# A change to a kernel

A Trainium2 kernel in Tile. Each change is traced through the code before it is run; then its result is given, and at the end why.

## The kernel

This version passes the check below. Parts that the changes do not touch are left out, as marked.

~~~python
from contextlib import ExitStack
import concourse.bass as bass
import concourse.tile as tile
from concourse import mybir
from concourse.masks import make_identity, make_upper_triangular
from concourse._compat import with_exitstack
F32 = mybir.dt.float32
BF16 = mybir.dt.bfloat16
I32 = mybir.dt.int32
U32 = mybir.dt.uint32
AF = mybir.ActivationFunctionType
ALU = mybir.AluOpType
AX = mybir.AxisListType
ET = mybir.EngineType
PSUM = bass.MemoryType.PSUM
@with_exitstack
def xattn_ffn(
    ctx: ExitStack,
    tc: tile.TileContext,
    x, ctx_in, ln1_g, ln1_b, ln2_g, ln2_b, Wq, bq, Wk, bk, Wv, bv, Wo, bo,
    ws1, bs1, ws2, bs2, We1, Be1, We2, Be2, Wr, br, out,
):
    nc = tc.nc
    P = 128
    EPS = 1e-5
    B, L1, D1 = x.shape
    L2, D2 = ctx_in.shape[1], ctx_in.shape[2]
    E = Wq.shape[1]
    NE, _, INTER = We1.shape
    NG = NE + 1
    KTOP = 3
    T = B * L1
    NT = T // P
    TPB = 4
    BLOCKS = [range(s, min(s + TPB, NT)) for s in range(0, NT, TPB)]
    C2 = D2 - P
    DA = D2 + 1
    CH = [(s, min(P, L2 - s)) for s in range(0, L2, P)]
    NCH = len(CH)
    GB = 4
    SC = float(E) ** -0.5
    NS = (KTOP * T + (P - 1) * NE) // P
    NU, NA, EB = 92, 54, 3
    NONE = float(1 << 20)
    WARM = 12
    CODE, IX, GT, XW = D1, D1 + 1, D1 + 4, D1 + 7
# ... lines 47 to 49 left out
    const = ctx.enter_context(tc.tile_pool(name="const", bufs=1))
    ps = ctx.enter_context(tc.tile_pool(name="ps", bufs=4, space=PSUM))
    dram = ctx.enter_context(tc.tile_pool(name="dram", bufs=1, space=bass.MemoryType.DRAM))
    xs_d = dram.tile([NE * T + P, XW], F32, tag="xs_d", name="xs_d")
    y_d = dram.tile([KTOP * T + NS * P, D1], F32, tag="y_d", name="y_d")
    shp = ctx.enter_context(tc.tile_pool(name="shp", bufs=2))
    in_order = ExitStack()
    in_order.enter_context(tc.manual_schedule(engines={ET.PE, ET.DVE, ET.Activation, ET.Pool, ET.SP}))
    pool = nc.gpsimd
    att_ctx = ExitStack()
    att = att_ctx.enter_context(tc.tile_pool(name="att", bufs=1))
    small = att_ctx.enter_context(tc.tile_pool(name="small", bufs=4))
    work = att_ctx.enter_context(tc.tile_pool(name="work", bufs=2))
    def ps_t(name):
        return ps.tile([P, 512], F32, tag="tp", name=name)
    def ps_m(name):
        return ps.tile([P, 512], F32, tag="mm", name=name)
    w2r = const.tile([P, NE, 2 * D1], F32, tag="w2r", name="w2r")
    w2v = We2.rearrange("e (p c) d -> p e (c d)", c=2)
    assert E <= D1 and D1 <= 2 * P
    free_e = [NE]
    def prep_t(n, cols):
        free_e[0] -= 1
        return w2r[:, free_e[0], : n * cols].rearrange("p (n c) -> p n c", n=n)
    def load_w(t_, w, eng):
        rows = w.shape[0]
        n = (rows + P - 1) // P
        if rows % P == 0:
            eng.dma_start(t_, w.rearrange("(c p) e -> p c e", p=P))
        else:
            for c in range(n):
                m = min(P, rows - c * P)
                eng.dma_start(t_[:m, c, :], w[c * P : c * P + m, :])
    ident = const.tile([P, P], F32, tag="ident", name="ident")
    make_identity(nc, ident)
    vrows = prep_t(1, D1)[:, 0, :]
    pool.memset(vrows[:8, :], 0.0)
    wq_sb, wk_sb, wv_sb, wo_sb = (prep_t(2, E) for _ in range(4))
    load_w(wq_sb, Wq, nc.sync)
    load_w(wk_sb, Wk, nc.sync)
    G1, B1, G2, B2, BQ, BK, BV = range(7)
    for r, v in enumerate((ln1_g, ln1_b, ln2_g, ln2_b, bq, bk, bv)):
        eng = pool if r == BV else nc.sync
        eng.dma_start(vrows[r : r + 1, : v.shape[0]], v[None, :])
    for i in range(WARM):
        nc.tensor.matmul(ps_t(f"warm{i}")[:, :P], ident, ident, start=True, stop=True)
    ZB = 3 * GB - 1
    zring = [att.tile([P, NCH, DA], F32, tag=f"z{q}", name=f"z{q}") for q in range(ZB)]
    for z in zring:
        pool.memset(z[:, :, D2:DA], 1.0)
    ztile = {}
    def load_ctx(b):
        z = zring[b % ZB]
        full = sum(1 for _, n in CH if n == P)
        nc.sync.dma_start(
            z[:, :full, :D2], ctx_in[b, : full * P, :].rearrange("(c p) d -> p c d", p=P)
        )
        for c in range(full, NCH):
            s, n = CH[c]
            nc.sync.dma_start(z[:n, c, :D2], ctx_in[b, s : s + n, :])
        ztile[b] = z
    xb = [
        const.tile([P, len(tiles), D1], F32, tag=f"x{k}", name=f"x{k}") for k, tiles in enumerate(BLOCKS)
    ]
    def load_x(t, n):
        k, j = divmod(t, TPB)
        nc.sync.dma_start(
            xb[k][:, j : j + n, :], xf[t * P : (t + n) * P, :].rearrange("(t p) d -> p t d", p=P)
        )
# ... lines 119 to 126 left out
    load_w(wv_sb, Wv, nc.sync)
    load_w(wo_sb, Wo, nc.sync)
    bo_t = prep_t(2, D1).rearrange("p n c -> p (n c)")
    nc.sync.dma_start(bo_t[:1, :D1], bo[None, :])
    pool.memset(bo_t[:1, D1 : D1 + 1], 1.0)
    pool.memset(bo_t[:1, D1 + 1 : D1 + C2], 0.0)
    pool.memset(bo_t[:1, D1 + C2 : D1 + C2 + 1], 1.0)
    last_row = bo_t[:1, D1 + 1 : D1 + 1 + C2]
    wr_sb = const.tile([P, 2, NE], F32, tag="wr", name="wr")
    br_bc = const.tile([P, NE], F32, tag="br", name="br_bc")
    b1r = const.tile([NG, INTER], F32, tag="b1r", name="b1r")
    b2 = const.tile([P, D1], F32, tag="b2", name="b2")
    ws1_sb = const.tile([P, 2, INTER], F32, tag="ws1", name="ws1_sb")
    ws2_sb = const.tile([P, 2, D1], F32, tag="ws2", name="ws2_sb")
    def load_router():
        nc.sync.dma_start(wr_sb, Wr.rearrange("(p c) e -> p c e", c=2))
        nc.sync.dma_start(br_bc, br[None, :].to_broadcast([P, NE]))
    def load_biases():
        nc.sync.dma_start(b1r[:NE, :], Be1)
        nc.sync.dma_start(b1r[NE:NG, :], bs1[None, :])
        for j in range(TPB):
            nc.sync.dma_start(b2[j * NG : j * NG + NE, :], Be2)
            nc.sync.dma_start(b2[j * NG + NE : (j + 1) * NG, :], bs2[None, :])
    def load_shared():
        nc.sync.dma_start(ws1_sb, ws1.rearrange("(p c) f -> p c f", c=2))
        nc.sync.dma_start(ws2_sb, ws2.rearrange("(p c) d -> p c d", c=2))
    def stats(src, dst, name):
        st = small.tile([P, 6], F32, tag="st", name=f"st_{name}")
        p = src.shape[0]
        nc.vector.bn_stats(st[:p, :], src)
        nc.vector.bn_aggr(dst, st[:p, :])
    GC = GB * NCH
    mhalf = att.tile([P, GC], F32, tag="mhalf", name="mhalf")
    pool.memset(mhalf, -0.5)
    def small_t(n, tag, name, bufs=3):
        return small.tile([P, n], F32, tag=tag, name=f"{tag}_{name}", bufs=bufs)
    def rough(v, n, tag, name):
        y = small_t(n, f"{tag}y", name)
        pool.tensor_tensor(y, v, mhalf[:, :n], ALU.pow)
        return y
    def newton(r, y, v, n, tag, name):
        s = small_t(n, f"{tag}s", name)
        if n == 1:
            nc.vector.tensor_scalar(s, y, y, v, ALU.mult, ALU.mult)
        else:
            nc.vector.tensor_tensor(s, y, y, ALU.mult)
            nc.vector.tensor_tensor(s, s, v, ALU.mult)
        nc.vector.scalar_tensor_tensor(r, s, 3.0, y, ALU.subtract, ALU.mult, reverse0=True)
    def normalise(dst, src, mv, r):
        nc.vector.tensor_scalar(dst, src, mv, r, ALU.subtract, ALU.mult)
    EDGES = [0, 1, 2, 4, 6, *range(8, B, GB), B]
    CG = [range(*e) for e in zip(EDGES, EDGES[1:])]
    CGOF = {b: (g, i) for g, bs in enumerate(CG) for i, b in enumerate(bs)}
    mvc = [att.tile([P, GC, 2], F32, tag=f"mvc{q}", name=f"mvc{q}") for q in range(3)]
    for m_ in mvc:
        pool.memset(m_, 1.0)
    vc, yc, rc, bc = {}, {}, {}, {}
    def ctx_stats(b):
        g, i = CGOF[b]
        st = small.tile([P, NCH, 6], F32, tag="stc", name=f"stc_{b}")
        for c, (_, n) in enumerate(CH):
            nc.vector.bn_stats(st[:n, c, :], ztile[b][:n, c, :D2])
        for c, (_, n) in enumerate(CH):
            nc.vector.bn_aggr(mvc[g % 3][:n, i * NCH + c, :], st[:n, c, :])
        if i + 1 == len(CG[g]):
            n = len(CG[g]) * NCH
            vc[g] = small_t(n, f"cv{n}", f"c{g}")
            pool.tensor_scalar(vc[g], mvc[g % 3][:, :n, 1], EPS, 4.0, ALU.add, ALU.mult)
    def ctx_rough(g):
        n = len(CG[g]) * NCH
        yc[g] = rough(vc[g], n, f"c{n}", f"c{g}")
    def ctx_rstd(g):
        n = len(CG[g]) * NCH
        rc[g] = small_t(n, f"cr{n}", f"c{g}")
        newton(rc[g], yc.pop(g), vc.pop(g), n, f"c{n}", f"c{g}")
        bc[g] = small_t(n, f"cb{n}", f"c{g}")
        nc.vector.scalar_tensor_tensor(bc[g], mvc[g % 3][:, :n, 0], -1.0, rc[g], ALU.mult, ALU.mult)
    XEDGES = [0, 2, 4, 6, 8, 12, 16, 20, NT]
    XG = [range(*e) for e in zip(XEDGES, XEDGES[1:])]
    mv1 = att.tile([P, NT, 2], F32, tag="mv1", name="mv1")
    r1 = att.tile([P, NT], F32, tag="r1", name="r1")
    b1x = att.tile([P, NT], F32, tag="b1x", name="b1x")
    yx = {}
    def token_stats(t):
        k, j = divmod(t, TPB)
        stats(xb[k][:, j, :], mv1[:, t, :], f"x{t}")
    def token_rough(g):
        n, ts = len(XG[g]), slice(XG[g][0], XG[g][-1] + 1)
        v = small_t(n, f"xv{n}", f"x{g}", 1)
        pool.tensor_scalar(v, mv1[:, ts, 1], 4.0 * (1.0 + EPS), 4.0 * EPS * EPS, ALU.mult, ALU.add)
        yx[g] = v, rough(v, n, f"x{n}", f"x{g}")
    def token_rstd(g):
        n, ts = len(XG[g]), slice(XG[g][0], XG[g][-1] + 1)
        v, y = yx.pop(g)
        newton(r1[:, ts], y, v, n, f"x{n}", f"x{g}")
        nc.vector.scalar_tensor_tensor(b1x[:, ts], mv1[:, ts, 0], -1.0, r1[:, ts], ALU.mult, ALU.mult)
    vcol = att.tile([P, 2, 8], F32, tag="vcol", name="vcol")
    g1s = att.tile([P, 2], F32, tag="g1s", name="g1s")
    def vectors():
        pt = ps_t("pv")
        for c in range(2):
            nc.tensor.transpose(pt[:, 8 * c : 8 * c + 8], vrows[:8, c * P : (c + 1) * P], ident[:8, :8])
        nc.vector.tensor_copy(vcol.rearrange("p c v -> p (c v)"), pt[:, :16])
        nc.vector.tensor_scalar(g1s, vcol[:, :, G1], SC, None, ALU.mult)
    KD1 = [(c, P) for c in range(D1 // P)]
    KD2 = [(0, P), (1, C2)]
    NEC = E // P
    AUG = [(0, 1, P), (1, 1 + P, C2)]
    def transposed(w_sb, kd, dst, name):
        rows = sum(m for _, m in kd)
        for ec in range(NEC):
            pt = ps_t(f"pt_{name}{ec}")
            for c, m in kd:
                nc.tensor.transpose(
                    pt[:, c * P : c * P + m], w_sb[:m, c, ec * P : (ec + 1) * P], ident[:m, :m]
                )
            nc.scalar.copy(dst[:, ec, :rows], pt[:, :rows])
    def with_gains(w_sb, dst):
        for c, m in KD2:
            nc.vector.tensor_scalar(dst[:m, c, :], w_sb[:m, c, :], vcol[:m, c, G2 : G2 + 1], None, ALU.mult)
    def without_first(w_sb, dst, name):
        for ec in range(NEC):
            pt = ps_t(f"pt_{name}{ec}")
            for c, m in KD2:
                nc.tensor.transpose(
                    pt[:, c * P : c * P + m], w_sb[:m, c, ec * P : (ec + 1) * P], ident[:m, :m]
                )
            nc.vector.tensor_copy(dst[:, ec, :1], pt[:, :1])
            nc.vector.tensor_scalar(dst[:, ec, 1:D2], pt[:, 1:D2], dst[:, ec, :1], None, ALU.subtract)
    def bias_cols(w_sb, kd, ln_b, bias, dst, name):
        for ec in range(NEC):
            pb = ps_m(f"{name}{ec}")
            for c, m in kd:
                nc.tensor.matmul(
                    pb[:, :1], w_sb[:m, c, ec * P : (ec + 1) * P], vcol[:m, c, ln_b : ln_b + 1],
                    start=(c == 0), stop=(c == len(kd) - 1),
                )
            nc.vector.tensor_tensor(dst(ec), pb[:, :1], vcol[:, ec, bias : bias + 1], ALU.add)
    wqT, wkT, wvT = (prep_t(NEC, n) for n in (D1, DA, DA))
    wkg, wvg = (prep_t(2, E) for _ in range(2))
    bqc = att.tile([P, NEC], F32, tag="bqc", name="bqc")
    m_sb = att.tile([P, 2, DA], F32, tag="m", name="m_sb")
    c_sb = att.tile([P, 2], F32, tag="c", name="c_sb")
    wvo = att.tile([P, 2, D1 + 1], F32, tag="wvo", name="wvo")
    qk = const.tile([P, 2, T], F32, tag="qk", name="qk")
    def fold_scores():
        for c in range(2):
            pm = ps_m(f"pm{c}")
            for ec in range(NEC):
                nc.tensor.matmul(
                    pm[:, :DA], wqT[:, ec, c * P : (c + 1) * P], wkT[:, ec, :],
                    start=(ec == 0), stop=(ec == NEC - 1),
                )
            nc.scalar.activation(m_sb[:, c, :], pm[:, :DA], AF.Copy, scale=g1s[:, c : c + 1])
        for c, s, m in AUG:
            pc = ps_m(f"pc{c}")
            for ec in range(NEC):
                nc.tensor.matmul(
                    pc[:m, :1], wkT[:, ec, s : s + m], bqc[:, ec : ec + 1],
                    start=(ec == 0), stop=(ec == NEC - 1),
                )
            nc.vector.tensor_scalar(c_sb[:m, c : c + 1], pc[:m, :1], SC, None, ALU.mult)
    def fold_values():
        pw = ps_m("pw0")
        for ec in range(NEC):
            nc.tensor.matmul(
                pw[:, :D1], wvT[:, ec, 1 : 1 + P], wo_sb[:, ec, :], start=(ec == 0), stop=(ec == NEC - 1)
            )
        nc.scalar.copy(wvo[:, 0, :D1], pw[:, :D1])
        pw = ps_m("pw1")
        for h in range(2):
            half = pw[h * C2 : (h + 1) * C2, :]
            nc.tensor.matmul(half[:, : D1 + 1], last_row, bo_t[:1, : D1 + 1], start=True, stop=False)
            for ec in range(NEC):
                nc.tensor.matmul(
                    half[:, :D1], wvT[:, ec, 1 + P : DA], wo_sb[:, ec, :], start=False, stop=(ec == NEC - 1)
                )
        nc.scalar.copy(wvo[:, 1, :], pw[:, : D1 + 1])
    b1c = const.tile([P, 2, NG], F32, tag="b1c", name="b1c")
    def shared_biases():
        for c in range(2):
            pt = ps_t(f"pb{c}")
            nc.tensor.transpose(pt[:, :NG], b1r[:, c::2], ident[:NG, :NG])
            nc.vector.tensor_copy(b1c[:, c, :], pt[:, :NG])
    def iota_t(shape, name, pattern, base=0, mult=0, pool=const):
        t_ = pool.tile(shape, F32, tag=name, name=name)
        nc.gpsimd.iota(
            t_, pattern=pattern, base=base, channel_multiplier=mult, allow_small_or_imprecise_dtypes=True
        )
        return t_
    pool.memset(wvo, 0.0)
    iota_u = const.tile([P, NE], U32, tag="iota_u", name="iota_u")
    pool.iota(iota_u, pattern=[[1, NE]], base=0, channel_multiplier=0)
    iota_p = iota_t([P, 1], "iota_p", [[0, 1]], mult=1)
    codes = iota_t([P, NT], "codes", [[KTOP * P, NT]], mult=KTOP)
    ecap = iota_t([P, NE], "ecap", [[T, NE]])
    tri = prep_t(1, P)[:, 0, :]
    make_upper_triangular(nc, tri, 1.0, diag=False)
    before = const.tile([P, P], BF16, tag="before", name="before")
    pool.tensor_copy(before, tri)
    ones = const.tile([P, P], BF16, tag="ones", name="ones")
    pool.memset(ones, 1.0)
    GM = 4
    iota0 = iota_t([P, NE], "iota0", [[1, NE]])
    iota1 = iota_t([P, NE], "iota1", [[1, NE]], base=NE)
    item = iota_t([P, 1], "item", [[0, 1]], mult=P)
    dump = iota_t([P, P], "dump", [[P, P]], base=KTOP * T, mult=1)
    transposed(wq_sb, KD1, wqT, "q")
    ctx_stats(0)
    ctx_rough(0)
    vectors()
    with_gains(wk_sb, wkg)
    for t in XG[0]:
        token_stats(t)
    token_rough(0)
    bias_cols(wq_sb, KD1, B1, BQ, lambda ec: bqc[:, ec : ec + 1], "bqc")
    bias_cols(wk_sb, KD2, B2, BK, lambda ec: wkT[:, ec, D2:DA], "bkc")
    without_first(wkg, wkT, "k")
    ctx_rstd(0)
    token_rstd(0)
    kk = iota_t([P, GM, KTOP], "kk", [[0, GM], [1, KTOP]])
    one, oh, onesf = (
        const.tile([P, n], F32, tag=name, name=name) for name, n in (("one", 2 * NE), ("oh", NG), ("onesf", P))
    )
    for t_ in (one, onesf):
        pool.memset(t_, 1.0)
    pool.memset(oh, 0.0)
    mv2 = const.tile([P, NT, 2], F32, tag="mv2", name="mv2")
    r2 = const.tile([P, NT, 3], F32, tag="r2", name="r2")
    def residual_factors(ts):
        pool.tensor_scalar(r2[:, ts, 1], r2[:, ts, 0], 1.0, None, ALU.add)
        pool.tensor_tensor(r2[:, ts, 2], r2[:, ts, 0], mv2[:, ts, 0], ALU.mult)
        pool.tensor_scalar(r2[:, ts, 2], r2[:, ts, 2], -1.0, None, ALU.mult)
    zT, zx = {}, {}
    def token_norm(t):
        k, j = divmod(t, TPB)
        zx[t] = work.tile([P, D1], F32, tag="zx", name=f"zx_{t}")
        nc.scalar.activation(
            zx[t], xb[k][:, j, :], AF.Identity, bias=b1x[:, t : t + 1], scale=r1[:, t : t + 1]
        )
    def token_transpose(t):
        pt = ps_t(f"px_{t}")
        z = zx.pop(t)
        for c in range(2):
            nc.tensor.transpose(pt[:, c * P : (c + 1) * P], z[:, c * P : (c + 1) * P], ident)
        zT[t] = work.tile([P, 2, P], F32, tag="zT", name=f"zT_{t}")
        nc.scalar.copy(zT[t].rearrange("p c q -> p (c q)"), pt[:, : 2 * P])
    def token_project(t):
        z = zT.pop(t)
        pq = ps_m(f"pq_{t}")
        for c, s, m in AUG:
            for d in range(2):
                nc.tensor.matmul(
                    pq[:m, c * P : (c + 1) * P], m_sb[:, d, s : s + m], z[:, d, :], start=(d == 0), stop=(d == 1)
                )
        for c, s, m in AUG:
            nc.scalar.activation(
                qk[:m, c, t * P : (t + 1) * P], pq[:m, c * P : (c + 1) * P], AF.Identity,
                bias=c_sb[:m, c : c + 1],
            )
    RING = 6 * P
    cT = att.tile([P, 2, RING], F32, tag="cT", name="cT")
    zTr, att_e, att_eT = {}, {}, {}
    FULL = sum(1 for _, n in CH if n == P)
    def ctx_normalise(b):
        g, i = CGOF[b]
        z = ztile[b]
        for c, (_, n) in enumerate(CH):
            u = i * NCH + c
            zc, rs = z[:n, c, :D2], rc[g][:n, u : u + 1]
            if c == NCH - 1:
                nc.scalar.activation(zc, zc, AF.Identity, bias=bc[g][:n, u : u + 1], scale=rs)
            else:
                normalise(zc, zc, mvc[g % 3][:n, u, 0:1], rs)
    def ctx_transpose(b):
        z = ztile[b]
        z2T = work.tile([P, 2, L2], F32, tag="z2T", name=f"z2T_{b}")
        for a, s, m in AUG:
            pt = ps_t(f"pz_{b}_{a}")
            for c, (ks, n) in enumerate(CH):
                nc.tensor.transpose(pt[:m, ks : ks + n], z[:n, c, s : s + m], ident[:n, :n])
            nc.scalar.copy(z2T[:m, a, :], pt[:m, :L2])
        zTr[b] = z2T
    def scores(b):
        z2T = zTr.pop(b)
        pss = ps_m(f"pss_{b}")
        for a, _, m in AUG:
            nc.tensor.matmul(
                pss[:L1, :L2], qk[:m, a, b * L1 : (b + 1) * L1], z2T[:m, a, :],
                start=(a == 0), stop=(a == 1),
            )
        nm = small.tile([P, 1], F32, tag="nm", name=f"nm_{b}")
        nc.vector.tensor_reduce(nm[:L1, :], pss[:L1, :L2], AX.X, ALU.max, negate=True)
        att_e[b] = pss, nm
    def exponentials(b):
        pss, nm = att_e[b]
        ex = work.tile([P, L2], F32, tag="ex", name=f"ex_{b}")
        nc.scalar.activation(ex[:L1, :], pss[:L1, :L2], AF.Exp, bias=nm[:L1, :])
        att_e[b] = ex
    def exp_transpose(b):
        ex = att_e.pop(b)
        exT = work.tile([P, NCH, L1], F32, tag="exT", name=f"exT_{b}")
        pt = ps_t(f"pe_{b}")
        for c, (ks, n) in enumerate(CH):
            nc.tensor.transpose(pt[:n, c * L1 : (c + 1) * L1], ex[:L1, ks : ks + n], ident[:L1, :L1])
        nc.scalar.copy(
            exT[:, :FULL, :].rearrange("p c q -> p (c q)"), pt[:, : FULL * L1]
        )
        for c in range(FULL, NCH):
            n = CH[c][1]
            nc.scalar.copy(exT[:n, c, :], pt[:n, c * L1 : (c + 1) * L1])
        att_eT[b] = exT
    def weighted(b):
        z, exT = ztile.pop(b), att_eT.pop(b)
        for a, s, m in AUG:
            pw = ps_m(f"pcx_{b}_{a}")
            for c, (_, n) in enumerate(CH):
                h = c % 2 if a else 0
                last = c + (2 if a else 1) >= NCH
                nc.tensor.matmul(
                    pw[h * C2 : h * C2 + m, :L1], z[:n, c, s : s + m], exT[:n, c, :], start=(c == h), stop=last
                )
            q = 0
            while q < L1:
                col = (b * L1 + q) % RING
                n = min(L1 - q, RING - col)
                nc.scalar.copy(cT[:, a, col : col + n], pw[:, q : q + n])
                q += n
    def project_out(t):
        k, j = divmod(t, TPB)
        xt = xb[k][:, j, :]
        po = ps_m(f"po_{t}")
        for a in range(2):
            nc.tensor.matmul(
                po[:, : D1 + 1], cT[:, a, t * P % RING : t * P % RING + P], wvo[:, a, :], start=(a == 0), stop=(a == 1)
            )
        rd = small.tile([P, 1], F32, tag="rd", name=f"rd_{t}")
        nc.vector.reciprocal(rd, po[:, D1 : D1 + 1])
        nc.vector.scalar_tensor_tensor(xt, po[:, :D1], rd, xt, ALU.mult, ALU.add)
        stats(xt, mv2[:, t, :], f"m{t}")
    xT = [qk[:, :, tiles[0] * P : (tiles[0] + len(tiles)) * P] for tiles in BLOCKS]
    gates = const.tile([P, 2, TPB, NG], F32, tag="gates", name="gates")
    nc.gpsimd.memset(gates, 1.0)
    written = {}
    spacer = const.tile([P, 1], F32, tag="spacer", name="spacer")
    def apart():
        nc.gpsimd.memset(spacer, 0.0)
    def scatter(group, dst, index, src):
        ins = nc.gpsimd.indirect_dma_start(
            out=dst, out_offset=bass.IndirectOffsetOnAxis(ap=index, axis=0), in_=src, in_offset=None
        ).ins
        if written.setdefault(group, []):
            tc.declare_no_dep(ins, group=group, reason="each row is written once")
        tc.add_to_no_dep_group(group, ins)
        written[group].append(ins.name)
    none = const.tile([P, XW], F32, tag="none", name="none")
    nc.gpsimd.memset(none, 0.0)
    nc.gpsimd.memset(none[:, CODE : CODE + 1], NONE)
    CLEAR = 4
    xse = xs_d[: NE * T, :].rearrange("(e r) w -> e r w", r=T)[:, :P, :].rearrange("e p w -> p e w")
    def clear(k):
        first_, last_ = k * NE // CLEAR, (k + 1) * NE // CLEAR
        nc.sync.dma_start(
            xse[:, first_:last_, :], none[:, None, :].to_broadcast([P, last_ - first_, XW])
        )
        if k == 0:
            nc.sync.dma_start(xs_d[NE * T :, :], none)
    def reads(group, ins, names=None):
        for name in names or written[group]:
            tc.add_manual_dep(
                ins.ins, name,
                mybir.DependencyInfo(mybir.DependencyClass.Sync, mybir.DependencyReason.DATA),
                reason="reads scattered rows",
            )
    upto = const.tile([P, 2 * NE], F32, tag="upto", name="upto")
    cnt = upto[:, NE:]
    eT = const.tile([1, 2 * P], I32, tag="eT", name="eT")
# ... lines 504 to 506 left out
    def tile_of(t):
        k, j = divmod(t, TPB)
        return xb[k][:, j, :], xT[k], slice(j * P, (j + 1) * P)
    def residual(t):
        xt, _, _ = tile_of(t)
        nc.vector.tensor_scalar(xt, xt, r2[:, t, 1:2], r2[:, t, 2:3], ALU.mult, ALU.add)
    EARLY = 2
    v2 = {}
    def route_var(ts):
        v2[ts[0]] = small_t(len(ts), f"mv{len(ts)}", f"m{ts[0]}")
        pool.tensor_scalar(v2[ts[0]], mv2[:, ts[0] : ts[-1] + 1, 1], EPS, 4.0, ALU.add, ALU.mult)
    def route_rough(ts):
        v2[ts[0]] = v2[ts[0]], rough(v2[ts[0]], len(ts), f"m{len(ts)}", f"m{ts[0]}")
    def route_rstd(ts):
        n, t = len(ts), ts[0]
        v, y = v2.pop(t)
        newton(r2[:, t : t + n, 0], y, v, n, f"m{n}", f"m{t}")
    def route_norm(t):
        xt, _, _ = tile_of(t)
        row = rows[t] = work.tile([P, XW], F32, tag="xl", name=f"xl_{t}", bufs=5)
        normalise(row[:, :D1], xt, mv2[:, t, 0:1], r2[:, t, 0:1])
    def route_turn(t):
        _, xk, tok = tile_of(t)
        pt = ps_t(f"pl_{t}")
        for c in range(2):
            nc.tensor.transpose(pt[:, c * P : (c + 1) * P], rows[t][:, c:D1:2], ident)
        nc.scalar.copy(xk[:, :, tok], pt[:, : 2 * P].rearrange("p (c q) -> p c q", c=2))
    def route_logits(t):
        _, xk, tok = tile_of(t)
        pr = routing[t] = ps_m(f"pr_{t}")
        for c in range(2):
            nc.tensor.matmul(pr[:, :NE], xk[:, c, tok], wr_sb[:, c, :], start=(c == 0), stop=(c == 1))
    def route_choice(t):
        pr = routing[t]
        lg = small.tile([P, NE], F32, tag="lg", name=f"lg_{t}")
        nc.vector.tensor_tensor(lg, pr[:, :NE], br_bc, ALU.add)
        m8 = small.tile([P, 8], F32, tag="m8", name=f"m8_{t}")
        nc.vector.max(m8, lg)
        i8 = small.tile([P, 8], U32, tag="i8", name=f"i8_{t}")
        nc.vector.max_index(i8, m8, lg)
        eq = small.tile([P, KTOP, NE], F32, tag="eq3", name=f"eq3_{t}", bufs=4)
# ... lines 548 to 552 left out
        mk = small.tile([P, NE], BF16, tag="mk", name=f"mk_{t}")
        nc.vector.tensor_reduce(mk, eq.rearrange("p k e -> p e k"), AX.X, ALU.max)
        routing[t] = (mk, eq, lg, m8, i8)
    def route_exp(t):
        mk, eq, lg, m8, i8 = routing[t]
        nm = small.tile([P, 1], F32, tag="nmr", name=f"nmr_{t}")
        nc.scalar.mul(nm, m8[:, 0:1], -1.0)
        er = small.tile([P, NE], F32, tag="er", name=f"er_{t}")
        se = small.tile([P, 1], F32, tag="se", name=f"se_{t}")
        nc.scalar.activation(er, lg, AF.Exp, bias=nm, accum_out=se)
        e3 = small.tile([P, KTOP], F32, tag="e3", name=f"e3_{t}")
        nc.scalar.activation(e3, m8[:, :KTOP], AF.Exp, bias=nm)
        nc.scalar.activation(rows[t][:, IX : IX + KTOP], i8[:, :KTOP], AF.Copy, bias=1.0)
        nc.scalar.copy(rows[t][:, CODE : CODE + 1], codes[:, t : t + 1])
        routing[t] = (mk, eq, er, se, e3)
    def route_gates(t):
        mk, eq, er, se, e3 = routing[t]
        rs = small.tile([P, 1], F32, tag="rs", name=f"rs_{t}")
        nc.vector.reciprocal(rs, se)
        nc.vector.scalar_tensor_tensor(gates[:, t // TPB % 2, t % TPB, :NE], mk, rs, er, ALU.mult, ALU.mult)
        routing[t] = (mk, eq, e3, rs)
    def route_shares(t):
        e3, rs = routing[t][2:]
        nc.scalar.activation(rows[t][:, GT : GT + KTOP], e3, AF.Copy, scale=rs)
    def route_count(t):
# ... lines 578 to 581 left out
        if t + 1 == NT:
            nc.tensor.matmul(pp[:, 32 : 32 + NE], onesf, sums[t], start=True, stop=False)
            nc.tensor.matmul(pp[:, 32 : 32 + NE], ones, mk, start=False, stop=True)
        else:
            if t == EB * TPB:
                nc.tensor.matmul(pp[:, 32 : 32 + NE], onesf, sums[t], start=True, stop=True)
            sums.append(const.tile([P, NE], F32, tag="sums", name=f"sums_{t}", bufs=2))
            pool.tensor_tensor(sums[t + 1], sums[t], mk, ALU.add)
        routing[t] = (pp, eq)
    def route_slots(t):
        pp, eq = routing.pop(t)
        nc.vector.tensor_tensor(eq, eq, pp[:, None, :NE].to_broadcast([P, KTOP, NE]), ALU.mult)
        su = routing[t] = small.tile([P, KTOP], U32, tag="su", name=f"su_{t}", bufs=6)
        nc.vector.tensor_reduce(su, eq, AX.X, ALU.max)
        if t == EB * TPB or t + 1 == NT:
            dst = upto[:, :NE] if t + 1 < NT else cnt
            nc.vector.tensor_tensor(dst, pp[:, 32 : 32 + NE], ecap, ALU.subtract)
    def route_scatter(t):
        su, row = routing.pop(t), rows.pop(t)
        if t // TPB < EARLY:
            residual_factors(slice(t, t + 1))
        for q in range(KTOP):
            apart()
            scatter("xs", xs_d, su[:, q : q + 1], row)
    def early_residual(t):
        xt, _, _ = tile_of(t)
        nc.scalar.activation(xt, xt, AF.Identity, bias=r2[:, t, 2:3], scale=r2[:, t, 1:2])
    def route_transpose(t):
        k, j = divmod(t, TPB)
        if j + 1 == len(BLOCKS[k]):
            pg = ps_t(f"pg_{t}")
            nc.tensor.transpose(pg[:, :P], gates[:, k % 2, :, :].rearrange("p j e -> p (j e)"), ident)
            gT_done.append(k)
            gT[k] = const.tile([P, P], F32, tag=f"gT{k}", name=f"gT_{k}")
            nc.scalar.copy(gT[k], pg[:, :P])
    hs = {}
    phs = {}
    def shared_half(k, f, psum):
        n = len(BLOCKS[k]) * P
        ph = phs[k, f] = psum(f"phs_{k}_{f}")
        for c in range(2):
            nc.tensor.matmul(
                ph[:, :n], ws1_sb[:, c, f::2], xT[k][:, c, :], start=(c == 0), stop=(c == 1)
            )
    def shared_gelu(k):
        n = len(BLOCKS[k]) * P
        h = hs[k] = shp.tile([P, 2, 512], F32, tag="hs", name=f"hs_{k}")
        for f in range(2):
            nc.scalar.activation(
                h[:, f, :n], phs.pop((k, f))[:, :n], AF.Gelu, bias=b1c[:, f, NE : NE + 1]
            )
    def shared_first(k):
        for f in range(2):
            shared_half(k, f, ps_m)
        shared_gelu(k)
    pys = {}
    def shared_py(t):
        new = t not in pys
        if new:
            pys[t] = (ps_m if t % TPB % 2 else ps_t)(f"pys_{t}")
        return new, pys[t]
    def shared_bias(t):
        k, j = divmod(t, TPB)
        new, py = shared_py(t)
        js = slice(j * NG, (j + 1) * NG)
        nc.tensor.matmul(py[:, :D1], gT[k][js, :], b2[js, :], start=new, stop=not new)
    def shared_mm(t):
        k, j = divmod(t, TPB)
        h = hs[k]
        new, py = shared_py(t)
        for f in range(2):
            nc.tensor.matmul(
                py[:, :D1], h[:, f, j * P : (j + 1) * P], ws2_sb[:, f, :],
                start=(new and f == 0), stop=(not new and f == 1),
            )
    def shared_add(t):
        xt, _, _ = tile_of(t)
        nc.vector.tensor_tensor(xt, pys.pop(t)[:, :D1], xt, ALU.add)
    def shared_second(k):
        for t in BLOCKS[k]:
            shared_bias(t)
        for t in BLOCKS[k]:
            shared_mm(t)
            shared_add(t)
    def at(t):
        return 1 - (-(t + 1) * P // L1)
    def projected(i):
        return [t for t in range(NT) if t * P // L1 == i]
    cstats = {0: (2, 3), 1: (4, 5), 2: (6, 7), 3: (8,), 4: (9,), 5: (10, 11), **{i: (i + 6,) for i in range(6, B - 6)}}
    crough = {bs[0] - 2: g for g, bs in enumerate(CG) if bs[0] > 2}
    crstd = {bs[0] - 1: g for g, bs in enumerate(CG) if bs[0]}
    tstats = {1: (4, 5), 2: (6, 7), 3: (8, 9), 4: (10, 11), **{t - 6: (t,) for t in range(12, NT)}}
    trstd = {3: 2, 4: 3, 8: 4, 11: 5, 15: 6, 20: 7}
    xloads = {2: (8, 4), 3: (12, 4), 5: (16, 4), 6: (20, 4), 7: (24, 1)}
    loads = {1: load_router, 3: load_biases, 5: load_shared}
    W2 = 6
    AHEAD = ZB - 3
    ctx_normalise(0)
    for t in projected(0):
        token_norm(t)
    fold_scores()
    for t in projected(0):
        token_transpose(t)
# ... lines 685 to 692 left out
    for i in range(B + 5):
        now, norm, logits, slots = ([t for t in range(NT) if at(t) == i - d] for d in range(4))
        scattered = [t for t in range(EARLY * TPB) if at(t) == i - 4]
        for b in range(AHEAD - 2, AHEAD + 1) if i == 0 else [i + AHEAD]:
            if b < B:
                load_ctx(b)
# ... lines 699 to 702 left out
        if 1 <= i <= CLEAR:
            clear(i - 1)
        for e in range((i - W2) * NE // (B - W2), min((i + 1 - W2) * NE // (B - W2), NE)) if i >= W2 else ():
            nc.sync.dma_start(w2r[:, e, :], w2v[:, e, :])
        if norm:
# ... lines 708 to 748 left out
        if norm:
            route_rstd(norm)
        for t in norm:
            route_norm(t)
        if 2 <= i < B + 2:
            weighted(i - 2)
        for t in projected(i + 2):
            token_norm(t)
        for t in logits:
            route_logits(t)
        for t in projected(i) if i else ():
            token_project(t)
        for t in projected(i + 1):
# ... lines 762 to 768 left out
        if now:
            route_var(now)
        for t in slots if i <= B else ():
            route_transpose(t)
        if i == 1:
            with_gains(wv_sb, wvg)
            without_first(wvg, wvT, "v")
            bias_cols(wv_sb, KD2, B2, BV, lambda ec: wvT[:, ec, D2:DA], "bvc")
        if i == 2:
            fold_values()
# ... lines 779 to 784 left out
        if i == B + 3:
            shared_half(1, 0, ps_m)
    residual_factors(slice(EARLY * TPB, NT))
    shared_gelu(0)
    shared_half(1, 1, ps_m)
    for t in range(3):
        shared_mm(t)
    shared_gelu(1)
    att_ctx.close()
    sel = ctx.enter_context(tc.tile_pool(name="sel", bufs=1, reuse_waits="tile"))
    def sel_t(shape, name, dt=F32):
        return sel.tile(shape, dt, tag=name, name=name)
    nt_i = sel_t([P, 2 * NE], "nt_i", I32)
    nc.vector.tensor_scalar(nt_i, upto, float(P - 1), None, ALU.add)
    nc.vector.tensor_scalar(nt_i, nt_i, -P, None, ALU.bitwise_and)
    ntf = sel_t([P, 2 * NE], "ntf")
    nc.vector.tensor_copy(ntf, nt_i)
# ... lines 802 to 806 left out
    nc.vector.scalar_tensor_tensor(ind, ends, item, one, ALU.is_le, ALU.mult, accum_out=vi)
    nc.vector.scalar_tensor_tensor(ind, ends, item, ntf, ALU.is_le, ALU.mult, accum_out=st0)
# ... lines 809 to 815 left out
    start = sel_t([P, 1], "start")
    nc.vector.scalar_tensor_tensor(start, nn, float(-P), base, ALU.add, ALU.min)
    nc.vector.tensor_scalar(start, start, 0.0, None, ALU.max)
    both = sel_t([P, 2], "both")
    nc.vector.scalar_tensor_tensor(both[:, 1:2], ei, float(T), start, ALU.mult, ALU.add)
    ec = both[:, 0:1]
    nc.vector.tensor_scalar(ec, ei, float(NE - 1), None, ALU.min)
    off = sel_t([P, 1], "off")
    nc.vector.tensor_tensor(off, base, start, ALU.subtract)
    diag = sel_t([P, 2 * P], "diag")
    nc.vector.tensor_scalar(diag[:, :P], ident, off, None, ALU.mult)
    ec1 = sel_t([P, 1], "ec1")
    nc.vector.tensor_scalar(ec1, ec, 1.0, None, ALU.add)
    nc.vector.tensor_scalar(diag[:, P:], ident, ec1, None, ALU.mult)
    nc.vector.tensor_scalar(oh[:, :NE], iota0, ec, None, ALU.is_equal)
    p_ec = ps_t("p_ec")
    for c in range(2):
        nc.tensor.transpose(p_ec[:1, c * P : (c + 1) * P], both[:, c : c + 1], ident)
    p_bc = ps_m("p_bc")
    nc.tensor.matmul(p_bc[:, : 2 * P], onesf, diag, start=True, stop=True)
    p_oh = ps_t("p_oh")
    nc.tensor.transpose(p_oh[:NG, :P], oh, ident)
# ... lines 838 to 842 left out
    ebc = const.tile([P, P], F32, tag="ebc", name="ebc")
# ... lines 844 to 846 left out
    PACK, BITS = 4, 5
# ... lines 848 to 856 left out
    spare = const.tile([P, P], F32, tag="spare", name="spare")
# ... lines 858 to 864 left out
    b1t = const.tile([P, 2, P], F32, tag="b1t", name="b1t")
# ... lines 866 to 874 left out
    early = ctx.enter_context(tc.tile_pool(name="early", bufs=1, reuse_waits="tile"))
    ysum = [
        xT[k] if k < EARLY else early.tile([P, 2, TPB * P], F32, tag=f"ysum{k}", name=f"ysum{k}")
# ... lines 878 to 881 left out
    slots = slot_ctx.enter_context(tc.tile_pool(name="slots", bufs=6, reuse_waits="tile"))
    hpool = slot_ctx.enter_context(tc.tile_pool(name="hpool", bufs=4, reuse_waits="tile"))
    wexp = slot_ctx.enter_context(tc.tile_pool(name="wexp", bufs=8, reuse_waits="tile"))
# ... lines 885 to 887 left out
    CLAMPED = "the numbers are bounded on the chip"
    def numbers(eng, src, first_, n, hi, **kw):
        _, vals = nc.values_load_multi_w_load_instructions(
            src[0:1, first_ : first_ + n], engines=[eng], min_val=0, max_val=hi,
            skip_runtime_bounds_check_because=CLAMPED, **kw,
        )
        return vals
    packed = []
    def fetch(q):
        tiles = range(q * GM, min((q + 1) * GM, NS))
        def rows_of():
            rs = numbers(ET.SP, eT, P + tiles[0], len(tiles), NE * T)
            g = xg[q] = hpool.tile([P, GM, XW], F32, tag="xg", name=f"xg_{q}", bufs=3)
            for j, i in enumerate(tiles):
                reads("xs", nc.sync.dma_start(g[:, j, :], xs_d[bass.ds(rs[j], P), :]))
        def weights():
            es = numbers(ET.SP, eT, tiles[0], len(tiles), NE - 1)
            for j, i in enumerate(tiles):
                w1t[i] = wexp.tile([P, 2 * INTER], F32, tag="w1", name=f"w1_{i}")
                nc.sync.dma_start(w1t[i], w1v[bass.ds(es[j], 1), :, :].rearrange("o p q -> p (o q)"))
        rows_of()
        weights()
    def sort_out(q):
# ... lines 911 to 913 left out
        eq = hpool.tile([P, GM, KTOP], F32, tag="eq", name=f"eq_{q}", bufs=2)
# ... lines 915 to 917 left out
        ge = hpool.tile([P, GM, KTOP], F32, tag="ge", name=f"ge_{q}", bufs=2)
        nc.vector.tensor_tensor(ge[:, :n, :], eq[:, :n, :], g[:, :, GT : GT + KTOP], ALU.mult)
        gate[q] = hpool.tile([P, GM], F32, tag="gate", name=f"gate_{q}")
        nc.vector.tensor_reduce(gate[q][:, :n], ge[:, :n, :], AX.X, ALU.add)
        cd = hpool.tile([P, GM, 1 + KTOP], F32, tag="cd", name=f"cd_{q}", bufs=2)
        nc.vector.tensor_tensor(cd[:, :n, 0], g[:, :, CODE], spare[:, s], ALU.add)
        nc.vector.tensor_tensor(cd[:, :n, 1:], eq[:, :n, :], kk[:, :n, :], ALU.mult)
        yrow[q] = hpool.tile([P, GM], U32, tag="yrow", name=f"yrow_{q}")
        yf = hpool.tile([P, GM], F32, tag="yf", name=f"yf_{q}", bufs=2)
        nc.vector.tensor_reduce(yf[:, :n], cd[:, :n, :], AX.X, ALU.add)
        nc.vector.tensor_tensor(yrow[q][:, :n], yf[:, :n], dump[:, s], ALU.min)
    def turn(i):
        g = xg[i // GM][:, i % GM, :D1]
        pt = ps_t(f"pg_{i}")
        for c in range(2):
            nc.tensor.transpose(pt[:, c * P : (c + 1) * P], g[:, c::2], ident)
        xgT[i] = hpool.tile([P, 2, P], F32, tag="xgT", name=f"xgT_{i}")
        nc.vector.tensor_copy(xgT[i].rearrange("p c s -> p (c s)"), pt[:, : 2 * P])
    def first(i):
# ... lines 937 to 944 left out
        hT[i] = hpool.tile([P, 2, P], F32, tag="hT", name=f"hT_{i}")
# ... lines 946 to 949 left out
    def second(i):
        h = hT.pop(i)
        py = ps_t(f"py_{i}")
# ... lines 953 to 959 left out
        ys = hpool.tile([P, D1], F32, tag="ys", name=f"ys_{i}", bufs=4)
# ... lines 961 to 966 left out
    FIRST, SECOND = 2, 4
    ye, done = {}, []
    def results(t, pool_, names=None):
        y3 = ye[t] = pool_.tile([P, KTOP, D1], F32, tag="ye", name=f"ye_{t}")
        ins = nc.sync.dma_start(y3.rearrange("p k d -> p (k d)"), yv[t])
        reads("y", ins, names)
        return ins
    def sum_up(t):
        k, j = divmod(t, TPB)
        y3 = ye.pop(t)
        nc.vector.tensor_tensor(y3[:, 0, :], y3[:, 0, :], y3[:, 1, :], ALU.add)
        dst = ysum[k][:, j // 2, j % 2 * D1 : (j % 2 + 1) * D1]
        nc.vector.tensor_tensor(dst, y3[:, 0, :], y3[:, 2, :], ALU.add)
    READ, LAG = (NA + SECOND + GM) // GM * GM, 2 * GM
# ... lines 981 to 1009 left out
    def registers():
        packed.extend(
            numbers(ET.PE, epT, 0, (NS + PACK - 1) // PACK, (1 << (PACK * BITS)) - 1, bass_reorder=False)
        )
        return nc.values_load_multi_w_load_instructions(
            tot_i, min_val=0, max_val=2 * P * P, skip_runtime_bounds_check_because=CLAMPED, bass_reorder=False
        )[1][0]
# ... lines 1017 to 1031 left out
    ypool = ctx.enter_context(tc.tile_pool(name="ypool", bufs=4, reuse_waits="tile"))
    y3s = {}
    def collect(k):
        y3 = y3s[k] = ypool.tile([P, TPB, KTOP, D1], F32, tag="y3", name=f"y3_{k}")
        for j, t in enumerate(BLOCKS[k]):
            reads("y", nc.sync.dma_start(y3[:, j, :, :].rearrange("p k d -> p (k d)"), yv[t]))
# ... lines 1038 to 1050 left out
    def store(k):
        tiles = BLOCKS[k]
        n = len(tiles) * P
        eng = pool if k < len(BLOCKS) - 2 else nc.scalar
        eng.dma_start(
            of[tiles[0] * P : tiles[0] * P + n, :].rearrange("(t p) d -> p t d", p=P), xb[k]
        )
    for k in range(EB, len(BLOCKS)):
        collect(k)
    TAIL = "t0 s0 t1 s1 f3 t2 e2 s2 f4 e3 t3 s3 f5 t4 e4 s4 f6 t5 e5 s5 t6 e6 s6"
# ... lines 1061 to 1064 left out
_INS = [
# ... lines 1066 to 1072 left out
_OUTS = [((32, 100, 256), "float32")]
def kernel(**inputs):
# ... lines 1075 to 1081 left out
    for name in _INS:
        a = _np.ascontiguousarray(inputs[name])
        arrays[f"in_{name}_dram"] = a
        args.append(nc.dram_tensor(f"in_{name}_dram", a.shape, _mybir.dt.from_np(a.dtype), kind="ExternalInput").ap())
    for i, (shape, dtype) in enumerate(_OUTS):
        dt = _mybir.dt.from_np(_np.dtype(dtype))
        args.append(nc.dram_tensor(f"out_{i}_dram", shape, dt, kind="ExternalOutput").ap())
# ... lines 1089 to 1094 left out
~~~

## The check

Each version is built for the chip and then run in the instruction-level simulator with its race detector on. The run must end, and the outputs must be finite and agree with the reference within bounds. A version can fail by a data race, a semaphore race, a deadlock, NaN or inf, wrong values, a read of memory that it has not written, or a refusal by the build. The simulator fills memory that was never written with NaN and refuses most reads of bytes that still belong to an earlier tile. Tile gives a tile its slot at its first write; tiles of one tag take their slots in the order in which the code first writes them, while other ready work may be reordered; a deadlock over slots is found when the kernel is built.

## Change 1, to the kernel above

~~~diff
--- before.py
+++ after.py
@@ -34,6 +34,7 @@
     TPB = 4
     BLOCKS = [range(s, min(s + TPB, NT)) for s in range(0, NT, TPB)]
     C2 = D2 - P
+    A2 = C2 + 1
     DA = D2 + 1
     CH = [(s, min(P, L2 - s)) for s in range(0, L2, P)]
     NCH = len(CH)
@@ -84,6 +85,7 @@
     make_identity(nc, ident)
     vrows = prep_t(1, D1)[:, 0, :]
     pool.memset(vrows[:8, :], 0.0)
+    pool.memset(vrows[:8, D2:DA], 1.0)
     wq_sb, wk_sb, wv_sb, wo_sb = (prep_t(2, E) for _ in range(4))
     load_w(wq_sb, Wq, nc.sync)
     load_w(wk_sb, Wk, nc.sync)
@@ -231,7 +233,8 @@
     KD1 = [(c, P) for c in range(D1 // P)]
     KD2 = [(0, P), (1, C2)]
     NEC = E // P
-    AUG = [(0, 1, P), (1, 1 + P, C2)]
+    AUG = [(0, 0, P), (1, P, A2)]
+    SUMS = [(0, 1, P), (1, 1 + P, C2)]
     def transposed(w_sb, kd, dst, name):
         rows = sum(m for _, m in kd)
         for ec in range(NEC):
@@ -263,7 +266,7 @@
                 )
             nc.vector.tensor_tensor(dst(ec), pb[:, :1], vcol[:, ec, bias : bias + 1], ALU.add)
     wqT, wkT, wvT = (prep_t(NEC, n) for n in (D1, DA, DA))
-    wkg, wvg = (prep_t(2, E) for _ in range(2))
+    wvg = prep_t(2, E)
     bqc = att.tile([P, NEC], F32, tag="bqc", name="bqc")
     m_sb = att.tile([P, 2, DA], F32, tag="m", name="m_sb")
     c_sb = att.tile([P, 2], F32, tag="c", name="c_sb")
@@ -285,7 +288,9 @@
                     pc[:m, :1], wkT[:, ec, s : s + m], bqc[:, ec : ec + 1],
                     start=(ec == 0), stop=(ec == NEC - 1),
                 )
-            nc.vector.tensor_scalar(c_sb[:m, c : c + 1], pc[:m, :1], SC, None, ALU.mult)
+            nc.vector.tensor_scalar(
+                c_sb[:m, c : c + 1], pc[:m, :1], vcol[:m, c, G2 : G2 + 1], SC, ALU.mult, ALU.mult
+            )
     def fold_values():
         pw = ps_m("pw0")
         for ec in range(NEC):
@@ -294,14 +299,12 @@
             )
         nc.scalar.copy(wvo[:, 0, :D1], pw[:, :D1])
         pw = ps_m("pw1")
-        for h in range(2):
-            half = pw[h * C2 : (h + 1) * C2, :]
-            nc.tensor.matmul(half[:, : D1 + 1], last_row, bo_t[:1, : D1 + 1], start=True, stop=False)
-            for ec in range(NEC):
-                nc.tensor.matmul(
-                    half[:, :D1], wvT[:, ec, 1 + P : DA], wo_sb[:, ec, :], start=False, stop=(ec == NEC - 1)
-                )
-        nc.scalar.copy(wvo[:, 1, :], pw[:, : D1 + 1])
+        nc.tensor.matmul(pw[:C2, : D1 + 1], last_row, bo_t[:1, : D1 + 1], start=True, stop=False)
+        for ec in range(NEC):
+            nc.tensor.matmul(
+                pw[:C2, :D1], wvT[:, ec, 1 + P : DA], wo_sb[:, ec, :], start=False, stop=(ec == NEC - 1)
+            )
+        nc.scalar.copy(wvo[:C2, 1, :], pw[:C2, : D1 + 1])
     b1c = const.tile([P, 2, NG], F32, tag="b1c", name="b1c")
     def shared_biases():
         for c in range(2):
@@ -332,16 +335,15 @@
     item = iota_t([P, 1], "item", [[0, 1]], mult=P)
     dump = iota_t([P, P], "dump", [[P, P]], base=KTOP * T, mult=1)
     transposed(wq_sb, KD1, wqT, "q")
+    transposed(wk_sb, KD2, wkT, "k")
     ctx_stats(0)
     ctx_rough(0)
     vectors()
-    with_gains(wk_sb, wkg)
     for t in XG[0]:
         token_stats(t)
     token_rough(0)
     bias_cols(wq_sb, KD1, B1, BQ, lambda ec: bqc[:, ec : ec + 1], "bqc")
     bias_cols(wk_sb, KD2, B2, BK, lambda ec: wkT[:, ec, D2:DA], "bkc")
-    without_first(wkg, wkT, "k")
     ctx_rstd(0)
     token_rstd(0)
     kk = iota_t([P, GM, KTOP], "kk", [[0, GM], [1, KTOP]])
@@ -382,10 +384,11 @@
         for c, s, m in AUG:
             nc.scalar.activation(
                 qk[:m, c, t * P : (t + 1) * P], pq[:m, c * P : (c + 1) * P], AF.Identity,
-                bias=c_sb[:m, c : c + 1],
+                bias=c_sb[:m, c : c + 1], scale=vcol[:m, c, G2 : G2 + 1],
             )
     RING = 6 * P
     cT = att.tile([P, 2, RING], F32, tag="cT", name="cT")
+    nc.gpsimd.memset(cT[C2:A2, 1, :], 0.0)
     zTr, att_e, att_eT = {}, {}, {}
     FULL = sum(1 for _, n in CH if n == P)
     def ctx_normalise(b):
@@ -425,7 +428,7 @@
         att_e[b] = ex
     def exp_transpose(b):
         ex = att_e.pop(b)
-        exT = work.tile([P, NCH, L1], F32, tag="exT", name=f"exT_{b}")
+        exT = work.tile([P, NCH, L1], F32, tag="exT", name=f"exT_{b}", bufs=3)
         pt = ps_t(f"pe_{b}")
         for c, (ks, n) in enumerate(CH):
             nc.tensor.transpose(pt[:n, c * L1 : (c + 1) * L1], ex[:L1, ks : ks + n], ident[:L1, :L1])
@@ -436,29 +439,41 @@
             n = CH[c][1]
             nc.scalar.copy(exT[:n, c, :], pt[:n, c * L1 : (c + 1) * L1])
         att_eT[b] = exT
+    def to_ring(b, a, src):
+        q = 0
+        while q < L1:
+            col = (b * L1 + q) % RING
+            n = min(L1 - q, RING - col)
+            nc.scalar.copy(cT[: src.shape[0], a, col : col + n], src[:, q : q + n])
+            q += n
     def weighted(b):
-        z, exT = ztile.pop(b), att_eT.pop(b)
-        for a, s, m in AUG:
-            pw = ps_m(f"pcx_{b}_{a}")
-            for c, (_, n) in enumerate(CH):
-                h = c % 2 if a else 0
-                last = c + (2 if a else 1) >= NCH
+        z, exT = ztile[b], att_eT[b]
+        _, s, m = SUMS[0]
+        pw = ps_m(f"pcx_{b}_0")
+        for c, (_, n) in enumerate(CH):
+            nc.tensor.matmul(
+                pw[:m, :L1], z[:n, c, s : s + m], exT[:n, c, :], start=(c == 0), stop=(c == NCH - 1)
+            )
+        to_ring(b, 0, pw[:m, :L1])
+    def weighted_rest(bs):
+        _, s, m = SUMS[1]
+        pw = ps_m(f"pcx_{bs[0]}_1")
+        for c, (_, n) in enumerate(CH):
+            for h, b in enumerate(bs):
                 nc.tensor.matmul(
-                    pw[h * C2 : h * C2 + m, :L1], z[:n, c, s : s + m], exT[:n, c, :], start=(c == h), stop=last
+                    pw[h * C2 : h * C2 + m, :L1], ztile[b][:n, c, s : s + m], att_eT[b][:n, c, :],
+                    start=(c == 0), stop=(c == NCH - 1),
                 )
-            q = 0
-            while q < L1:
-                col = (b * L1 + q) % RING
-                n = min(L1 - q, RING - col)
-                nc.scalar.copy(cT[:, a, col : col + n], pw[:, q : q + n])
-                q += n
+        for h, b in enumerate(bs):
+            del ztile[b], att_eT[b]
+            to_ring(b, 1, pw[h * C2 : h * C2 + m, :L1])
     def project_out(t):
         k, j = divmod(t, TPB)
         xt = xb[k][:, j, :]
         po = ps_m(f"po_{t}")
-        for a in range(2):
+        for a, _, m in AUG:
             nc.tensor.matmul(
-                po[:, : D1 + 1], cT[:, a, t * P % RING : t * P % RING + P], wvo[:, a, :], start=(a == 0), stop=(a == 1)
+                po[:, : D1 + 1], cT[:m, a, t * P % RING : t * P % RING + P], wvo[:m, a, :], start=(a == 0), stop=(a == 1)
             )
         rd = small.tile([P, 1], F32, tag="rd", name=f"rd_{t}")
         nc.vector.reciprocal(rd, po[:, D1 : D1 + 1])
@@ -663,8 +678,11 @@
         for t in BLOCKS[k]:
             shared_mm(t)
             shared_add(t)
+    PAIRS = {**{b: (b - 1, b) for b in range(1, B - 4, 2)}, **{b: (b,) for b in range(B - 4, B)}}
     def at(t):
-        return 1 - (-(t + 1) * P // L1)
+        last = -(-(t + 1) * P // L1) - 1
+        ready = 2 + min(b for b in PAIRS if b >= last)
+        return max(ready, at(t - 1) + 1) if t else ready
     def projected(i):
         return [t for t in range(NT) if t * P // L1 == i]
     cstats = {0: (2, 3), 1: (4, 5), 2: (6, 7), 3: (8,), 4: (9,), 5: (10, 11), **{i: (i + 6,) for i in range(6, B - 6)}}
@@ -675,7 +693,7 @@
     xloads = {2: (8, 4), 3: (12, 4), 5: (16, 4), 6: (20, 4), 7: (24, 1)}
     loads = {1: load_router, 3: load_biases, 5: load_shared}
     W2 = 6
-    AHEAD = ZB - 3
+    AHEAD = ZB - 4
     ctx_normalise(0)
     for t in projected(0):
         token_norm(t)
@@ -752,6 +770,8 @@
             route_norm(t)
         if 2 <= i < B + 2:
             weighted(i - 2)
+            if i - 2 in PAIRS:
+                weighted_rest(PAIRS[i - 2])
         for t in projected(i + 2):
             token_norm(t)
         for t in logits:
~~~

### Trace

1. Hunks in order.
- `A2 = C2 + 1`: a new constant.
- `pool.memset(vrows[:8, D2:DA], 1.0)`: one column of the vector rows.
- `AUG` is now (0,0,P),(1,P,A2), and the old ranges become `SUMS`.
- `wkg` goes, so `wvg` and `tri` move up one prep slot in `w2r`.
- `c_sb` takes the gain as scalar, with SC second.
- In chunk 1, `fold_values` fills only `wvo[:C2, 1, :]`.
- `wkT` now comes from `transposed`.
- `qk` activations gain a `scale`.
- `cT[C2:A2, 1, :]` is zeroed.
- `exT` gets bufs=3.
- `weighted` splits; `weighted_rest` puts two batches in one bank.
- `project_out` uses row counts m.
- `PAIRS`, `at` and `AHEAD` change the schedule.

2. Sizes. `_OUTS` gives B=32, L1=100, D1=256, so T=3200 and NT=25. The old copy of two C2 halves into all 128 rows of `wvo` gives C2=64, so D2=192, DA=193, A2=65. `gT[k][js, :]` starting at j*NG with four blocks in 128 rows gives NG=32, NE=31. L2 is not printed.

3. Does the score algebra hold? The old form dropped feature 0 after subtracting its column; columns 1..192 were 191 features and the ones column. The new `AUG` covers columns 0..127 and 128..192: all 192 features plus column 192. `wkT[:, ec, :192]` is written by `transposed` (rows=128+64) and column 192 by `bias_cols(... wkT[:, ec, D2:DA] ...)`, so all 193 columns exist before `fold_scores`. `qk` = g2*pq + g2*SC*pc, the gain moved from the weights to the query side. Equivalent.

4. Column 192 must carry gain 1. Chunk 1, partition 64 of `vcol` comes from `vrows[:8, 192]`. That column is 0.0, then 1.0, and the DMA of `ln2_g` writes only `: v.shape[0]`, columns 0..191. So `vcol[64, 1, G2]` = 1.0. The other rows there are used with m=64 where B2 is involved. The memset precedes the DMAs in code order, and Tile orders the overlapping writes.

5. Operands: `tensor_scalar(c_sb[:m], pc[:m,:1], vcol[:m,c,G2:G2+1], SC, mult, mult)` has one PSUM tensor input, a [P,1] scalar and an immediate, which is legal on VectorE. The ACTIVATE with pointer scale and bias is the documented func(scale*in+bias). m=65 rows starting at partition 0 are fine for matmul outputs and for `z2T[:65]`, `qk[:65]`.

6. Is anything read unwritten in `scores`? `z2T[:65,1,:]` and `qk[:65,1,...]` are written with the same `AUG`; z column 192 is the ring's 1.0 and `normalise` touches only `:D2`. `pq` keeps two sequential groups in one bank; the second start clears bits, not data, and the first group is finished. Closed.

7. The value side. `SUMS` keeps columns 1..128 and 129..192, so row 63 of chunk 1 is the sum of exponentials. `last_row` has its 1 at index 63, which puts bo and the divisor column in row 63 of `wvo[:64,1]`. `project_out` reads 65 rows: `wvo` row 64 is 0 from `pool.memset(wvo, 0.0)`, and `cT` row 64 is 0 from the new memset at partition 64. `to_ring` writes only 64 rows. The product is 0*0, finite.

8. `weighted_rest` in PSUM: bs=(0,1) puts b=0 on partitions 0..63 and b=1 on 64..127, both with `start=(c == 0)`, interleaved. The Trainium skill's PSUM page states that the zero region is bank × the quadrants written, and groups in different quadrants are independent. Quadrants 0,1 against 2,3: no clearing across. Row tiles all start at partition 0. ScalarE reads after every matmul of the tile, by Tile's dependency. The copy for h=1 goes from partitions 64..127 to 0..63; each operand has its own start address and 64 rows from 64 fit.

9. Coverage of `PAIRS`: keys 1,3,...,27 as pairs cover 0..27, and 28..31 are single. Each batch is deleted once. `weighted(b)` runs at i=b+2, and rest for even b at i=b+3.

10. Is z overwritten early? Batch b+11 shares b's tile. With AHEAD=7 its load comes at i=b+4, after rest at b+3. The first trip loads 5,6,7; old loads were 6,7,8. The preload is in omitted lines; if it already covers 5, the second load rewrites the same bytes before any normalise, and `cstats` reaches 5 only at i=1. Stats need i+6 and loads have reached i+7. Middle trip i=12: stats 18, loaded up to 19.

11. `exT` slots. `exp_transpose` calls are in omitted lines. With the old two slots, allocation of j could be at j+1 before `weighted(j-1)`, or at j after `weighted(j-2)`. In the first case, at i=b+2 (b odd) tiles b-1, b, b+1 are live: three. Tile b+2 comes at b+3 after rest freed b-1. In the second case j-2, j-1, j are live: three. Three slots suffice both ways.

12. `at`: old 3,4,5,7,8,9,10,12,... New 3,5,6,7,9,10,11,13,14,15,17,18,19,20,21,23,24,25,27,...,33. Does t=1 have its data? It needs batches 1 and 2; pair (2,3) finishes at i=5, at(1)=5. t=24: last=31, at=33; slots at 36, the last trip of `range(B + 5)`. `project_out` must follow `weighted_rest` within a trip; its call is omitted, but the old `at` needed the same position after `weighted`. Tokens with slots by i<=32 are t<=20 under both formulas, so the split at B is unmoved.

13. Longer runs: 17..21 and 27..33, where old runs reached four. Old 7..10 already put now, norm, logits and slots in one trip, so PSUM demand has no new peak; `weighted` and rest take at most the two "mm" tiles of before. `xl` bufs=5 covers rows living at+1..at+3; the early tokens form runs of at most three.

14. Ring of 768 columns: the last write reaches 3200, reusing 2432 and below; token 18 is read at i=27, well before 33. `cT` is safe.

15. Prep slots: `wvg` is now e=21, `tri` e=20; `w2r` loads start at i=6 from e=0, and reach them long after i=1. Space grows by one `exT`, about a kilobyte; the total cannot be formed.

16. Weighing: no fault found in the printed lines. Riskiest access is row 64 in `project_out`, closed by `nc.gpsimd.memset(cT[C2:A2, 1, :], 0.0)` and the zeroing of `wvo`; next is z reuse, closed by `AHEAD = ZB - 4`. Remaining doubt lies with space and the omitted schedule lines. The forecast is that the check should pass.

Verdict before the run: it passes the check (chance of passing: 80 in 100).

### Result

The version passed the check. It also gave the right result on a Trainium2 chip.

## Why change 1 passed

A near version read memory that it had not written, or went out of bounds:

~~~text
RuntimeError: Attempt to read data for sbuf tensor upto_310 (id: 78) accessed memory that's partially uninitialized
~~~

From that version to this one:

~~~diff
--- before.py
+++ after.py
@@ -679,5 +679,5 @@
             shared_mm(t)
             shared_add(t)
-    PAIRS = {1: (0, 1), **{b: (b - 1, b) for b in range(3, B - 2, 2)}, B - 2: (B - 2,), B - 1: (B - 1,)}
+    PAIRS = {**{b: (b - 1, b) for b in range(1, B - 4, 2)}, **{b: (b,) for b in range(B - 4, B)}}
     def at(t):
         last = -(-(t + 1) * P // L1) - 1
~~~

The tightest place is the end of the schedule. `cnt`, the second half of `upto`, is written only in `route_slots` under `t + 1 == NT`, so token 24 must reach its slots step. The list `slots` holds tokens with `at(t) == i - 3`, and `range(B + 5)` ends at trip 36, so at(24) may be at most 33. `at` also forces one trip per token through `at(t - 1) + 1`, so any delay late in the run carries to the end.

The line that holds it is `**{b: (b,) for b in range(B - 4, B)}`. With batches 28 to 31 alone, tokens 21 to 24, whose last batches are 28, 29, 30 and 31, get 30, 31, 32 and 33. Token 24 gets its slots in trip 36.

The near version still paired (28, 29). Token 21 then waits for key 29 and gets 31, and tokens 22, 23 and 24 are pushed to 32, 33 and 34. Slots for token 24 would fall in trip 37, which does not exist, so `cnt` stays unwritten. The message names `upto_310` as partially uninitialized; the reader is likely `nc.vector.tensor_scalar(nt_i, upto, ...)`. The rule comes from the code and the checker's refusal of unwritten reads. The call of `route_slots` itself is left out.

The trace in hindsight. Step 12 decided it: it computed at(24)=33 and slots at 36, "the last trip". Step 16 then ranked row 64 of `cT` and z reuse as the riskiest and omitted this zero-margin end, which the near run shows to be the place that broke.

Step 9 is false in "rest for even b at i=b+3": batches 28 and 30 are single, so theirs run at b+2, trips 30 and 32; this is earlier and harmless. Recounting the `at` list, the z ring and the prep slots finds no other false value.

Steps 10, 11, 12 and 13 lean partly on left-out calls (preload, `exp_transpose`, `project_out`, scatter). The pass settles those doubts and space for the simulator, and the chip's right result supports them there.

To carry over. When a change delays when pipelined items become ready and forces one item per trip, compute the last item's final stage against the loop's last trip, and check what that stage alone writes.
